# A change to a kernel

A Trainium2 kernel in raw Bass. Each change is traced through the code before it is run; then its result is given, and at the end why.

## The inputs

From the reference program:

~~~python
kernel_name = 'mk_cond_resid_d4_seqx_r8_055f47'
~~~

The reference program's inputs, by name, type and shape:

~~~text
x: float32 [8, 128, 512]
itok_B_2_6: int32 [8]
itok_B_1_7: int32 [8]
itok_B_0_23: int32 [8]
itok_Bx16_0_63: int32 [8, 16]
itok_B_207_1644: int32 [8]
L0_cond_W_gate: float32 [1376, 512]
L0_cond_W_up: float32 [1376, 512]
L0_cond_W_down: float32 [512, 1376]
L0_cond_A_gate: float32 [1, 16, 16, 512]
L0_cond_B_gate: float32 [1, 16, 1376, 16]
L0_cond_A_up: float32 [1, 16, 16, 512]
L0_cond_B_up: float32 [1, 16, 1376, 16]
L0_cond_A_down: float32 [1, 16, 16, 1376]
L0_cond_B_down: float32 [1, 16, 512, 16]
L1_cond_weight: float32 [512, 512]
L1_cond_bias: float32 [512]
L1_cond_lora_a_weights: float32 [8, 16, 512]
L1_cond_lora_b_weights: float32 [8, 512, 16]
L1_cond_scaling_factors: float32 [8]
L2_cond_W: float32 [512, 512]
L2_cond_b: float32 [512]
L2_cond_lora_As: float32 [32, 512, 16]
L2_cond_lora_Bs: float32 [32, 16, 512]
L3_cond_Wq: float32 [4096, 512]
L3_cond_Wk: float32 [1024, 512]
L3_cond_Wv: float32 [1024, 512]
L3_cond_Wo: float32 [512, 4096]
L3_cond_q_norm_w: float32 [128]
L3_cond_k_norm_w: float32 [128]
L3_cond_k_cache: float32 [64, 32, 8, 128]
L3_cond_v_cache: float32 [64, 32, 8, 128]
~~~

## The kernel

This version passes the check below. Parts that the changes do not touch are left out, as marked.

~~~python
from collections import namedtuple
from contextlib import ExitStack
import numpy as np
import concourse.bass as bass
from concourse import mybir
F32 = mybir.dt.float32
F32R = mybir.dt.float32r
I32 = mybir.dt.int32
F16 = mybir.dt.float16
ALU = mybir.AluOpType
ACT = mybir.ActivationFunctionType
AX = mybir.AxisListType
P = 128
B, S, H = 8, 128, 512
KT = H // P
R = 16
# ... lines 17 to 23 left out
D, HQ, HK = 128, 32, 8
REP = HQ // HK
# ... lines 26 to 30 left out
G = 2
NPAIR = HK // G
HP = G * REP
# ... lines 34 to 39 left out
FIRST = 1
ROUND = 1.5 * 2.0 ** 23
NRING = 8
BLOCK = 32
NCHUNK = 3 * KT + HP
PASSES = ((0, 0), (0, 1), (1, 0))
HALF = REP // 2
# ... lines 47 to 53 left out
    def value(self, back=0):
        return self.base + (self.n - back)
def build_program(nc, a):
# ... lines 57 to 61 left out
    with ctx:
# ... lines 63 to 66 left out
        bank = [ctx.enter_context(nc.psum_tensor(f"bank{i}", [P, 512], F32)) for i in range(2)]
# ... lines 68 to 246 left out
        def b_chunk(j):
            i = [j < e for _, e in B_TILES].index(True)
# ... lines 249 to 256 left out
        with nc.Block() as block:
            @block.sync
            def _(sp):
                pages_of, load_keys, load_rope, load_values, load_weights, turn_probs, run_attention = attention.sync(sp)
                def load_x(c):
                    for k in range(KT):
                        sp.dma_start(xT[:, k, half(c)], a["x_in"][:, k, half(c)]).then_inc(s_x[c * KT + k], 16)
# ... lines 264 to 267 left out
                def adapter_of(i, count):
                    held = [sp.alloc_register(f"adapter{i}_{b}") for b in range(B)]
                    sp.load(held, adapters[0:1, i, :])
                    return [sp.snap(r, donate=True, min_val=0, max_val=count - 1) for r in held]
                load_x(0)
                load_x(1)
                sp.wait_ge(s_small, 16)
                own = adapter_of(0, R)
                for b in range(B):
                    sp.dma_start(a_raw[:, b, :], a["a_gate_up"][bass.ds(own[b], 1)].rearrange("o p n -> (o p) n")).then_inc(s_araw, 16)
# ... lines 278 to 283 left out
                for j in range(2, FT):
                    sp.wait_ge(s_wlo0, 2 * (j - 1))
                    load_gate_up(j)
                    if j == 3:
                        for b in range(B):
                            sp.dma_start(ad_raw[:, b, :], a["a_down"][bass.ds(own[b], 1)].rearrange("o p n -> (o p) n")).then_inc(s_adraw, 16)
# ... lines 290 to 295 left out
                own = adapter_of(1, 8)
                sp.wait_ge(s_act, 2 * FT)
                for b in range(B):
                    sp.dma_start(flat(a12_raw[0][:, b], "k r"), a["a1"][bass.ds(own[b], 1)].rearrange("o p n -> (o p) n")).then_inc(s_a12[0], 16)
# ... lines 300 to 302 left out
                own = adapter_of(2, 32)
                for b in range(B):
                    sp.dma_start(flat(a12_raw[1][:, b], "k r"), a["a2"][bass.ds(own[b], 1)].rearrange("o p n -> (o p) n")).then_inc(s_a12[1], 16)
# ... lines 306 to 317 left out
                load_weights(0, 0, 6)
                sp.wait_ge(s_d, 2 * FT)
                load_weights(0, 6, NRING)
                sp.wait_ge(s_grp, 2 * KT)
                load_keys(0, 0, pages)
                load_weights(0, NRING, 3 * KT)
# ... lines 324 to 327 left out
                load_weights(0, 3 * KT, 4 * KT)
# ... lines 329 to 333 left out
                load_weights(0, 4 * KT, NCHUNK)
# ... lines 335 to 349 left out
            def _(pool):
                prepare, low_weights, number_keys, split_keys, clear_bias, run_attention = attention.gpsimd(pool)
# ... lines 352 to 379 left out
                low_weights(0, 0, 1)
                pool.wait_ge(s_tloh, 4)
                low_weights(0, 1, 3)
                pool.wait_ge(s_xl, 3 * KT)
                low_weights(0, 3, 7)
                pool.wait_ge(s_mask, 5)
                low_weights(0, 7, 9)
                pool.wait_ge(s_mask, 6)
                low_weights(0, 9, 11)
                pool.wait_ge(s_xl, 5 * KT)
                number_keys()
                low_weights(0, 11, 3 * KT)
# ... lines 392 to 400 left out
            def _(pe):
# ... lines 402 to 569 left out
            def _(act_e):
# ... lines 571 to 739 left out
            def _(dve):
# ... lines 741 to 1018 left out
def build_attention(nc, a, tensor, sem, bank, wide, tail, ident, seq_f, table, prime, ss, var, rs, nt, first_root, mx, nm, den, rden, rden_rows, q_scale,
# ... lines 1020 to 1028 left out
    w_ring = [place(32768 + i * 2048 if i < 6 else 151552 + (i - 6) * 2048, f"w_ring{i}", [P, H]) for i in range(NRING)]
# ... lines 1030 to 1033 left out
    pr_third = place(145408, "pr_third", [P, HALF, NK])
    pr = [pr_third[:, h, :] for h in range(HALF)] + [place(163840 + h * 2560, f"pr{REP + HALF + h}", [P, NK]) for h in range(HALF)]
    raw0, raw = (place(o, n, [P, REP, NK]) for n, o in (("first_raw", 135168), ("raw", 45056)))
    parts0, parts = ([place(o, f"{n}{i}", [P, 2, HALF, NK], F16) for i, o in enumerate(at)] for n, at in (("first_parts", (110592, 50176)), ("parts", (135168, 140288))))
    turned0 = place(82944, "turned0", [P, 2, HALF * JT, S], F16)
    turned = [[turned0[:, 0], turned0[:, 1]], [place(o, f"turned1_{i}", [P, HALF * JT, S], F16)[:, :, :] for i, o in enumerate((183296, 205824))]]
    turned_third = [place(145408 + i * 2560, f"turned_third{i}", [P, HALF * JT, S], F16)[:, :, :] for i in range(2)]
    spread = place(140288, "spread", [P, G, REP * S])
# ... lines 1042 to 1068 left out
    s_wl = [sem(f"weight_chunk_loaded{i}") for i in range(NRING)]
# ... lines 1070 to 1086 left out
    s_spread = sem("one_over_denominators_spread")
    s_norm = sem("values_normalised")
# ... lines 1089 to 1099 left out
    s_half = sem("probs_first_part_ready")
# ... lines 1101 to 1106 left out
    c_free = [sem(f"chunk_free{i}") for i in range(2)]
# ... lines 1108 to 1112 left out
    def weight_place(i, part):
        if i < KT:
            return wkvT[:, part, i, :]
        if i < 3 * KT:
            return wqT[i // KT - 1][:, part, i % KT, :]
        return woT[part][:, i - 3 * KT, :]
    def chunks_done(pair, count):
        return pair * NCHUNK + count
    def uses(slot):
        return len(range(slot, NCHUNK, NRING))
    def loaded(pair, i):
        return pair * (16 * uses(i % NRING)) + 16 * (i // NRING + 1)
    def room(pair, i):
        return chunks_done(pair, i - NRING + 1) if i >= NRING else chunks_done(pair - 1, i + NRING * (uses(i) - 1) + 1)
    EARLY = {"next": ((0, 1), (2,), (3, 4), (5, 6, 7)), "out": ((), (), (12, 13, 14), (15, 16, 17)), None: ((),) * 4}
    def late(extra, h, first_unit):
        if extra == "next":
            return [h + 8] if h < 4 else []
        if extra == "out" and first_unit:
            return [h + 17] if h < 3 else []
        return [h + 14] if extra == "out" and h in (4, 5) else []
    def chunk_pair(pair, extra):
        return pair + 1 if extra == "next" else pair
    k_pages = a["k_pages"]
# ... lines 1137 to 1143 stand in the diff
        done = min(max(b - THIRDS[0], 0), len(THIRDS)) if isinstance(b, int) else b - THIRDS[0]
        return done + pair * len(THIRDS)
    ROOT_STEPS = 12
    def second_queries_late(pair, b, front, back):
        if front and back and isinstance(b, int) and (b == 0 or pair == 0 and b == 1):
            return pair + 1
        return 0
    def turns(eng, turn):
        def before(n):
            return [n * TURN[i] + FRONT[i] - TURN[i] for i in range(2)]
        turn(0, 0, [0, 0], True, False, False, "out", False, True)
        turn(0, 1, before(1), True, True, False, None, True, True)
        for pair in range(NPAIR):
            if pair:
                turn(pair, 0, before(pair * B), True, True, True, None, True, True)
                turn(pair, 1, before(pair * B + 1), True, True, True, "out", True, True)
# ... lines 1160 to 1166 stand in the diff
    def head(h):
        i = h if h < REP else h + G
        return slice(i, i + 1)
    def gpsimd(pool):
        def prepare():
            for i, primed in enumerate((s_vs, s_pv, s_carry, c_free[0], c_free[1], t_free[0], t_free[1],
                                        s_sfree, s_o, s_yadd, s_rope, s_klo)):
                nc.gpsimd.memset(prime[:, i:i + 1], 0.0).then_inc(primed, FIRST)
            nc.gpsimd.memset(prime[:, 17:18], 0.0).then_inc(s_sfull, HP)
            nc.gpsimd.memset(rden[:, :], 1.0).then_inc(s_keyno, 1)
            nc.gpsimd.memset(tick[:, 1:3], 0.0).then_inc(s_keyno, 1)
            pool.wait_ge(s_keyno, 2)
        def number_keys():
            nc.gpsimd.iota(key_no[:, :], [[1, L]], base=0, channel_multiplier=0,
                           allow_small_or_imprecise_dtypes=True).then_inc(s_keyno, 1)
        def clear_bias():
            nc.gpsimd.memset(bias[:, L:NK], 0.0).then_inc(s_keyno, 1)
        CARRIES = 7
        THIRD_CARRIES = CARRIES + 2
        NCARRY = CARRIES * B + 2 * len(THIRDS)
        def carry(n):
            pool.wait_ge(s_carry, n + FIRST)
            nc.gpsimd.tensor_tensor(tick[:, 2:3], tick[:, 1:2], tick[:, 1:2], ALU.add).then_inc(s_carry, 1)
        def split_keys(u, n):
# ... lines 1191 to 1197 left out
                                    ALU.subtract).then_inc(s_klo, 1)
        def low_weights(pair, first, end):
            for i in range(first, end):
                pool.wait_ge(s_whi, chunks_done(pair, i + 1))
                nc.gpsimd.tensor_tensor(weight_place(i, 1), w_ring[i % NRING][:, :], weight_place(i, 0), ALU.subtract).then_inc(s_wlo, 1)
        def share_room(u, stored):
            if stored:
                pool.wait_ge(s_out, u * 16 - 16)
            nc.gpsimd.tensor_tensor(tick[:, 3:4], tick[:, 1:2], tick[:, 1:2], ALU.add).then_inc(s_yfree, 1)
        def add_share(u, b, n):
            pool.wait_ge(s_yadd, u + 1 + FIRST)
            carry(n)
            nc.gpsimd.dma_start(out[bass.ds(b, 1)].rearrange("o p h -> (o p) h"), y[:, :], accum_op=ALU.add).then_inc(s_out, 16)
        def split_values(u, n, high_too):
            if high_too:
                pool.wait_ge(s_vnew, u + 1)
                pool.wait_ge(s_v, u * (16 * NPP) + 16 * NPP)
                pool.wait_ge(s_pv, u * G + FIRST)
                carry(n)
                nc.gpsimd.tensor_copy(vt[0][:, :, :], v_raw[:, :, :]).then_inc(s_vhi, 1)
                pool.wait_ge(s_vhi, u + 1)
            else:
                pool.wait_ge(s_vhi, u + 1)
                carry(n)
# ... lines 1222 to 1227 stand in the diff
            if rest_too:
                make_rest(u, before, k, first_turn)
        def make_rest(u, before, k, first_turn):
            pool.wait_ge(s_half, u * 2 + before + (k + 1))
            src, dst = (raw0, parts0) if first_turn else (raw, parts)
            nc.gpsimd.tensor_tensor(dst[k][:, 1], src[:, k * HALF:(k + 1) * HALF, :], dst[k][:, 0], ALU.subtract).then_inc(s_rest[k], HALF)
        def halve_third(u, before, n):
            pool.wait_ge(s_exp, u * HP + 3 * HALF)
            for i in range(2):
                pool.wait_ge(s_turned[0][i], (u + before) * 16 + 16)
            carry(n)
            nc.gpsimd.tensor_copy(parts[0][:, 0], pr_third[:, :, :]).then_inc(s_half, 1)
            pool.wait_ge(s_half, u * 2 + before + 3)
            nc.gpsimd.tensor_tensor(parts[0][:, 1], pr_third[:, :, :], parts[0][:, 0], ALU.subtract).then_inc(s_rest[0], HALF)
        def low_turned_third(u, before, n):
            pool.wait_ge(s_turned[0][1], (u + before) * 16 + 32)
            pool.wait_ge(s_pv, u * G + 1 + FIRST)
            carry(n)
            nc.gpsimd.tensor_copy(prT[1][:, 0:HALF].rearrange("p h j q -> p (h j) q"), turned_third[1]).then_inc(s_tl, 1)
        def low_turned(u, before, n, k):
            pool.wait_ge(s_turned[k][1], (u if k else u + before) * 16 + 16)
            if k:
                pool.wait_ge(s_th[0], u + before + 1)
                pool.wait_ge(s_tl, u * 2 + before + 1)
            carry(n)
            nc.gpsimd.tensor_copy(prT[1][:, k * HALF:(k + 1) * HALF].rearrange("p h j q -> p (h j) q"), turned[k][1]).then_inc(s_tl, 1)
        def turn(pair, b, n, share, then_x, extra=None, rest_low=None, left=()):
            u = unit(pair, b)
            before = thirds(pair, b)
            own = chunk_pair(pair, extra)
            first_turn = extra and share is None
            if extra == "next":
                low_weights(own, 0, 2)
            if share is not None and not has_third(b - 1):
                add_share(u - 2, share, n)
                n = n + 1
            if not first_turn:
                pool.wait_ge(s_rope, u * G + G + FIRST)
                split_keys(u, n)
                n = n + 1
            if has_third(b - 1):
                low_turned_third(u - 1, thirds(pair, b - 1), n)
                add_share(u - 2, share, n + 1)
                n = n + 2
            if left:
                low_weights(0, *left)
            if extra == "next":
                low_weights(own, 2, 2 * KT)
            elif extra == "out" and not first_turn:
                low_weights(own, 3 * KT, 4 * KT - 1)
            if first_turn:
                pool.wait_ge(s_grp, 6 * KT)
                clear_bias()
            if not has_third(b - 1):
                share_room(u, share is not None)
            if extra == "out" and not first_turn:
                low_weights(own, 4 * KT - 1, 4 * KT + 1)
            if first_turn:
                rest_low(2)
                rest_low(3)
                pool.wait_ge(s_xl, 6 * KT)
                for i in (4, 7):
# ... lines 1290 to 1296 stand in the diff
                make_rest(u, before, 1, True)
                pool.wait_ge(s_x6, 16)
                pool.wait_ge(s_xs[1], 16 * 2)
                split_values(u, n + 2, False)
            else:
                split_values(u, n, not extra)
                halve(u, before, n + 1, 0, False, extra != "next")
# ... lines 1304 to 1309 stand in the diff
                if extra == "next":
                    pool.wait_ge(s_rest[1], u * HALF + HALF)
                    low_weights(own, 2 * KT, 3 * KT)
                elif extra == "out":
                    low_weights(own, 4 * KT + 1, NCHUNK)
# ... lines 1315 to 1346 stand in the diff
    def sync(sp):
        def pages_of(site, pair, b):
            held = [sp.alloc_register(f"page{site}_{pair}_{j}") for j in range(NPP)]
            sp.load(held, table[0:1, bass.ds(b, 1), :].rearrange("p b j -> p (b j)"))
            return [sp.snap(r, donate=True, min_val=0, max_val=PAGES - 1) for r in held]
        def load_keys(pair, b, pages, first=0, end=NPP):
            sp.wait_ge(s_klo, unit(pair, b) + FIRST)
            for j in range(first, end):
                page = pages[j]
                sp.dma_start(k_raw[:, j, :, :].rearrange("p g s -> p (g s)"),
                             k_pages[pair, bass.ds(page, 1)].rearrange("o d n -> (o d) n")).then_inc(s_k, 16)
        def load_rope(pair, b):
            sp.wait_ge(s_rope, unit(pair, b) * G + FIRST)
            sp.dma_start(rope[:, :, :].rearrange("p i d -> p (i d)"),
                         rope_scratch[bass.ds(b, 1)].rearrange("o p n -> (o p) n")).then_inc(s_ropel, 16)
        def load_values(pair, b, pages, first=0, end=NPP):
            sp.wait_ge(s_vs, unit(pair, b) + FIRST)
            for j in range(first, end):
                page = pages[j]
                i = j % (P // PSIZE)
                sp.dma_start(v_raw[i * PSIZE:(i + 1) * PSIZE, j // (P // PSIZE), :],
                             v_pages[pair, bass.ds(page, 1)].rearrange("o s n -> (o s) n")).then_inc(s_v, 16)
        def load_weights(pair, first, end):
            for i in range(first, end):
                if not isinstance(pair, int) or i >= NRING:
                    sp.wait_ge(s_wlo, room(pair, i))
                chunk = a["pair_weights"][pair * NCHUNK + i] if isinstance(pair, int) else a["pair_weights"][bass.ds(pair * NCHUNK + i, 1)].rearrange("o p n -> (o p) n")
                sp.dma_start(w_ring[i % NRING][:, :], chunk).then_inc(s_wl[i % NRING], 16)
        def turn_part(pair, b, k, i):
            u, before = unit(pair, b), thirds(pair, b)
            first_turn = isinstance(u, int) and u == 0
            src = parts0 if first_turn else parts
# ... lines 1379 to 1381 left out
            if first_turn and (k, i) == (0, 1):
                sp.wait_ge(s_x6, 16)
            if i:
                sp.wait_ge(s_rest[k], (u if k else u + before) * HALF + HALF)
# ... lines 1386 to 1389 left out
        def turn_third(pair, b):
            u, before = unit(pair, b), thirds(pair, b)
            sp.wait_ge(s_rest[0], (u + before) * HALF + 2 * HALF)
            for i in range(2):
                sp.sem_inc(s_seen, 1)
                sp.dma_start_transpose(turned_third[i], parts[0][:, i].rearrange("p h n -> p (h n)")).then_inc(s_turned[0][i], 16)
        def turn_probs(pair, b):
            for k, i in ((0, 0), (0, 1), (1, 0), (1, 1)):
                turn_part(pair, b, k, i)
        def load_unit(site, pair, b):
            pages = pages_of(site, pair, b)
            if has_third(b - 1):
                load_rope(pair, b)
                load_keys(pair, b, pages, 0, NPP - 2)
                turn_part(pair, b - 1, 0, 0)
                load_keys(pair, b, pages, NPP - 2)
                turn_part(pair, b - 1, 0, 1)
                turn_part(pair, b - 1, 1, 0)
                turn_part(pair, b - 1, 1, 1)
                load_values(pair, b, pages, 0, VALUES_FIRST)
                turn_third(pair, b - 1)
                load_values(pair, b, pages, VALUES_FIRST)
            else:
                load_rope(pair, b)
                load_keys(pair, b, pages, 0, KEYS_FIRST)
                turn_probs(pair, b - 1)
                load_keys(pair, b, pages, KEYS_FIRST)
# ... lines 1417 to 1432 stand in the diff
                load_rope(pair + 1, 0)
                load_keys(pair + 1, 0, pages, 0, KEYS_FIRST)
                turn_probs(pair, B - 1)
                load_keys(pair + 1, 0, pages, KEYS_FIRST)
                load_weights(pair + 1, 3 * KT, 4 * KT)
                load_values(pair + 1, 0, pages)
                load_weights(pair + 1, 4 * KT, NCHUNK)
                pages = pages_of(4, pair, 1)
                load_rope(pair + 1, 1)
                load_keys(pair + 1, 1, pages, 0, KEYS_FIRST)
                turn_probs(pair + 1, 0)
                load_keys(pair + 1, 1, pages, KEYS_FIRST)
                load_values(pair + 1, 1, pages)
# ... lines 1446 to 1452 stand in the diff
            sp.dma_start(w_ring[0][:, :], out[B - 1]).then_inc(s_last, 16)
            sp.wait_ge(s_lastadd, 1)
            sp.dma_start(out[B - 1], w_ring[1][:, :]).then_inc(s_laststored, 16)
            sp.wait_ge(s_laststored, 16)
        return pages_of, load_keys, load_rope, load_values, load_weights, turn_probs, run
    def tensor_engine(pe, rest):
        def turn(pair, b, before, front, back, share, extra, projected, ahead):
            n, u, w = unit(pair, b), unit(pair, b - 1), unit(pair, b - 2)
            full = [Count(c, before[i]) for i, c in enumerate(c_full)]
            def begin(i):
                pe.wait_ge(c_free[i], full[i].value() + FIRST)
            before_back, third = thirds(pair, b - 1), back and has_third(b - 1)
            first_turn = isinstance(b, int) and b == 0
            NPROD = KT * len(PASSES)
            AHEAD = [0] + [1 + 3 * h for h in range(HP - 1)] + [2 * NPROD]
            def project(i, w, first=0, count=NPROD, ready=None, x=xTb if back else xh[:, 0]):
                if first == 0:
                    begin(i)
                for step in range(first, first + count):
                    k, (x_part, w_part) = step // 3, PASSES[step % 3]
                    if ready is not None and step % 3 == 0:
                        pe.wait_ge(s_wlo, ready + k + 1)
                    last = nc.tensor.matmul(bank[i][:, :], x[:, x_part, k, :], w[:, w_part, k, :],
# ... lines 1476 to 1479 left out
            def project_ahead(first, end):
                if first == 0 and end:
                    pe.wait_ge(s_xt, n * 16 + 16)
                while first < end:
                    which, step = divmod(first, NPROD)
                    if which and step == 0 and second_queries_late(pair, b, front, back):
                        pe.wait_ge(s_second_root, second_queries_late(pair, b, front, back) * ROOT_STEPS)
                    count = min(end - first, NPROD - step)
                    project(*first_two[which], step, count, chunks_done(pair + 1, which * KT) if extra == "next" else None, xTb)
# ... lines 1489 to 1494 left out
            def probs_of(g, j):
                return [pr[i][:, j * P:(j + 1) * P] for i in range(HALF if third else 0, REP)]
# ... lines 1497 to 1535 left out
            elif front:
# ... lines 1537 to 1543 left out
            shares_first = share and first_turn
            if front and not shares_first:
                project(0, wqT[1], ready=chunks_done(pair, 2 * KT) if first_turn else None)
# ... lines 1547 to 1549 left out
            def output(place, of, h0, m):
# ... lines 1551 to 1555 left out
                for o_part, w_parts in ((0, (0, 1)), (1, (0,))):
                    if g and o_part:
                        pe.wait_ge(s_o, of * G + g + 1 + FIRST)
                    for h in range(h0, h0 + m):
                        if share and front and not o_part and (h == 0 or h > REP):
                            pe.wait_ge(s_wlo, chunks_done(pair, 0) if isinstance(b, int) and b < 2 else chunks_done(pair, 3 * KT + max(h, REP) + 1))
# ... lines 1562 to 1565 left out
            if share:
# ... lines 1567 to 1569 left out
            if front and shares_first:
                project(0, wqT[1], ready=chunks_done(pair, 2 * KT))
            if back and not front:
# ... lines 1573 to 1575 left out
            by_pairs = front and back and not share
            if front:
                pe.wait_ge(s_step, n * NSTEP + TURNED)
                transposes(1, [ra[:, i, :] for i in range(REP)])
            if back:
                pe.wait_ge(s_th[0], u + before_back + 1)
# ... lines 1582 to 1585 left out
                if by_pairs:
                    sums(0, range(JT), (0, 1), 0, 0, HALF)
                    pe.wait_ge(s_tl, u * 2 + before_back + 1)
                    sums(0, range(JT), (0,), 1, 0, HALF)
                    pe.wait_ge(s_th[1], u + 1)
                    sums(0, range(JT), (0, 1), 0, HALF)
                else:
                    highs = sums(0, range(JT), (0, 1), 0)
                low_heads = HALF if by_pairs else 0
                if third:
# ... lines 1596 to 1598 left out
                    pe.wait_ge(s_tl, u * 2 + before_back + 2)
                    sums(0, range(JT), (0,), 1).then_inc(s_pv, 1)
                    probs_wide(1, 1)
                elif front:
                    pe.wait_ge(s_tl, u * 2 + before_back + 2)
                    sums(0, (0, 1), (0,), 1, low_heads)
                    if not share or shares_first:
                        begin(0)
                    probs_wide(1, 0)
                else:
                    highs.then_inc(s_ph, 1)
                    pe.wait_ge(s_tl, u * 2 + before_back + 2)
                    sums(0, range(JT), (0,), 1).then_inc(s_pv, 1)
            if front:
                if not back:
                    rest.fourth_quarter()
                if not third:
                    pe.wait_ge(s_rope, n * G + 2 + FIRST)
                    transposes(0, [ra[:, REP + i, :] for i in range(G)])
            if back and front and not third:
                sums(0, (2, 3), (0,), 1, low_heads)
                probs_wide(1, 1)
            if front:
                transposes(1, [ra[:, REP + G + i, :] for i in range(REP)])
                rotated = full[1].value()
            if back and front:
                if not third:
                    sums(0, (JT - 1,), (0,), 1, low_heads).then_inc(s_pv, 1)
                transposes(0, probs_of(1, JT - 1))
            if third:
                pe.wait_ge(s_yadd, u + FIRST)
                pe.wait_ge(s_th[0], u + before_back + 2)
# ... lines 1631 to 1637 left out
                pe.wait_ge(s_tl, u * 2 + before_back + 3)
# ... lines 1639 to 1646 left out
            if back and not front:
                output(tail[0], u, 0, REP)
                output(tail[0], u, REP, REP).then_inc(s_y, 1)
            if front:
# ... lines 1651 to 1656 left out
                for h in range(HP):
                    if h == REP:
                        pe.wait_ge(c_free[1], rotated + FIRST)
# ... lines 1660 to 1667 left out
        turns(pe, turn)
    def scalar(act):
        ac = nc.scalar
        def high_weights(pair, i):
            act.wait_ge(s_wl[i % NRING], loaded(pair, i))
            ac.copy(weight_place(i, 0), w_ring[i % NRING][:, :]).then_inc(s_whi, 1)
        def turn(pair, b, before, front, back, share, extra, projected, ahead, rest):
            n, u, w = unit(pair, b), unit(pair, b - 1), unit(pair, b - 2)
            full0 = Count(c_full[0], before[0])
            before_front, before_back, third = thirds(pair, b), thirds(pair, b - 1), back and has_third(b - 1)
            first_head = HALF if third else 0
# ... lines 1679 to 1682 left out
            def load_x(b):
                act.dma_start(xTb[:, :, :, :].rearrange("p i k c -> p (i k c)").bitcast(F32),
                              x_scratch[bass.ds(b, 1)].rearrange("o p n -> (o p) n")).then_inc(s_xt, 16)
            def squares(i, h0, m):
# ... lines 1687 to 1693 left out
                last.then_inc(c_free[i], 1)
# ... lines 1695 to 1697 left out
            def high_probs(w):
                act.wait_ge(t_full[w], u + 1)
                if not front:
# ... lines 1701 to 1703 left out
            def high_turned_third():
                act.wait_ge(s_turned[0][0], (u + before_back) * 16 + 32)
                ac.copy(prT[0][:, 0:HALF].rearrange("p h j q -> p (h j) q"), turned_third[0]).then_inc(s_th[0], 1)
            def high_turned(of, before_it, k, first_probs):
                of_part = of if k else of + before_it
                act.wait_ge(s_turned[k][0], of_part * 16 + 16)
                act.wait_ge(s_rest[k], of_part * HALF + HALF)
                if k and first_probs:
                    act.wait_ge(s_turned[k][1], 16)
                ac.copy(prT[0][:, k * HALF:(k + 1) * HALF].rearrange("p h j q -> p (h j) q"), turned[k][0]).then_inc(s_th[k], 1)
            def copy_values(g):
                act.wait_ge(s_norm, u * G + g + 1)
# ... lines 1716 to 1738 left out
            def spread_shares():
                act.wait_ge(s_den, u * (16 * P // BLOCK) + 16 * P // BLOCK)
                act.wait_ge(s_turned[1][1], u * 16 + 16)
                act.dma_start(spread[:, :, :].rearrange("p g n -> p (g n)"),
                              share_scratch.rearrange("(o h) p -> o (h p)", o=1).to_broadcast([P, HP * P])).then_inc(s_spread, 16)
# ... lines 1744 to 1747 left out
                    act.wait_ge(s_vs, n + FIRST)
                    ac.copy(v_raw[:, LT, :], bank[0][:, G * D:2 * G * D]).then_inc(s_vnew, 1)
                else:
                    act.wait_ge(s_rope, n * G + FIRST)
                    ac.copy(qk[:, :, :], bank[0][:, G * D:2 * G * D].rearrange("p (h d) -> p h d", d=D)).then_inc(s_vheld, 1)
                act.wait_ge(s_rope, n * G + FIRST)
                if back:
                    act.wait_ge(s_o, u * G + 1 + FIRST)
                elif not first_unit:
                    act.wait_ge(m_free[0], B // 2)
                ac.copy(qk[:, :, :] if first_unit else keys_in_psum, bank[0][:, 0:G * D].rearrange("p (h d) -> p h d", d=D)).then_inc(s_kc, 1)
                act.wait_ge(s_kc, n + 1)
                squares(0, REP, G)
            def copy_share():
                act.wait_ge(s_yfree, n)
                act.wait_ge(s_y, w + 1)
                ac.copy(y[:, :], tail[1][:, :]).then_inc(s_yadd, 1)
            shares_first = share and front and isinstance(b, int) and b == 0
            if projected:
                full0.n += 1
            elif front:
                new_keys_values(n, True)
                rest.token(2)
            if front:
# ... lines 1772 to 1777 stand in the diff
                    high_turned(u, before_back, 1, True)
                if shares_first:
                    high_turned(u, before_back, 1, False)
                    store_shares()
                    copy_share()
                arrive()
                squares(0, REP + G, REP)
                if not back:
                    act.wait_ge(s_xs[0], 16 * BLK)
                if ahead and not third:
                    load_x((b + 1) % B if isinstance(b, int) else b + 1)
                if not back:
                    for i in range(3 * KT, 4 * KT + 1):
                        high_weights(pair, i)
            if back and not shares_first:
                store_shares()
# ... lines 1794 to 1804 stand in the diff
                if back:
                    act.wait_ge(s_tl, u * 2 + before_back + 2)
# ... lines 1807 to 1814 stand in the diff
            if third:
                high_probs(1)
            if front:
                high(1, 3, qT[:, 1, :], bank[1][:, :])
            if back:
                if not third:
                    high_probs(1)
                act.wait_ge(c_full[0], before[0] + (4 if front else 1))
                ac.copy(prT[0][:, first_head:, JT - 1, :], bank[0][:, 0:heads_there * S].rearrange("p (h q) -> p h q", h=heads_there)).then_inc(s_phi, 1)
                early(3)
                copy_values(0)
            if front and back and extra:
                high_values()
            if back and not front:
                copy_values(1)
            if not back:
                rest.updated()
            if front:
                for h in range(HP):
# ... lines 1834 to 1840 stand in the diff
                    if not back and h == REP:
                        for i in range(2):
                            act.wait_ge(m_full[i], B // 2)
                        act.wait_ge(s_xl, 6 * KT)
                        high_values()
# ... lines 1846 to 1852 stand in the diff
                act.wait_ge(s_x5, 16)
        def first_rope():
            ac.copy(rope[:, :, :], rope_all[:, 0].rearrange("p i j d -> p (i j) d")).then_inc(s_ropel, 16)
        def run(rest):
            turns(act, lambda *args: turn(*args, rest))
        return high_weights, first_rope, run
    def vector(dve, rest):
        v = nc.vector
        half = D // 2
        def turn(pair, b, before, front, back, share, extra, projected, ahead):
            n, u = unit(pair, b), unit(pair, b - 1)
            before_front, third = thirds(pair, b), back and has_third(b - 1)
            first_head = HALF if third else 0
            heads_there = REP - first_head
            full1 = Count(c_full[1], before[1])
            at = Count(s_step, n * NSTEP)
            def then(ins):
                at.inc(ins)
                dve.wait_ge(s_step, at.value())
            def arrive():
                full1.n += 1
                dve.wait_ge(c_full[1], full1.value())
            if back:
                spare = wide[1][:, 0:(REP + G) * D].rearrange("p (h d) -> p h d", d=D)
# ... lines 1877 to 1879 left out
            late = second_queries_late(pair, b, front, back)
            at_second = Count(s_second_root, late * ROOT_STEPS - ROOT_STEPS) if late else None
# ... lines 1882 to 1900 left out
            def first_root_of(heads):
                for _ in inverse_root(heads, (x_[:, heads], root[:, heads]), then):
                    pass
            second = slice(REP + G, NH)
            second_root = inverse_root(second, [bank[1][:, i * REP:(i + 1) * REP] for i in range(2)], then_second)
# ... lines 1906 to 1918 left out
            def low_probs(w):
                if not front or third:
# ... lines 1921 to 1925 left out
            def low_new():
                dve.wait_ge(s_phi, u * 3 + 3)
                v.tensor_tensor(prT[1][:, first_head:, JT - 1, :], bank[0][:, 0:heads_there * S].rearrange("p (h q) -> p h q", h=heads_there),
                                prT[0][:, first_head:, JT - 1, :], ALU.subtract).then_inc(c_free[0], 1)
            def rest_of(h):
                dve.wait_ge(s_half, n * 2 + before_front + (h // HALF + 1))
                of, whole = (parts, raw) if back else (parts0, raw0)
                first, second = (of[h // HALF][:, i, h % HALF, :] for i in range(2))
                v.tensor_tensor(second, whole[:, h, :], first, ALU.subtract).then_inc(s_rest[h // HALF], 1)
            def halves(t):
                return t.rearrange("p (c k) -> p c k", c=2)
            def low(nth, i, dst, src, high_part):
                dve.wait_ge(s_high, n * NHIGH + nth)
                v.tensor_tensor(dst, src, high_part, ALU.subtract).then_inc(c_free[i], 1)
# ... lines 1940 to 1955 left out
            def normalise(g):
                dve.wait_ge(s_pv, u * G + g + 1 + FIRST)
                dve.wait_ge(s_spread, u * 16 + 16)
                v.tensor_tensor(tail[g][:, :], tail[g][:, :], spread[:, g, :], ALU.mult).then_inc(s_norm, 1)
# ... lines 1960 to 1962 left out
            if front:
# ... lines 1964 to 1969 left out
            else:
                dve.wait_ge(c_free[0], before[0] + 2 + FIRST)
                rotate(REP + G, REP, ((REP + G, REP, 0, second_q),)).then_inc(s_rope, 1)
            if front:
                if late:
                    dve.wait_ge(c_free[0], before[0] + 1 + FIRST)
                    dve.wait_ge(c_free[1], before[1] + 1 + FIRST)
                    first_root_of(slice(0, REP + G))
                else:
                    dve.wait_ge(c_free[0], before[0] + 2 + FIRST)
# ... lines 1980 to 1982 left out
                if late:
                    dve.wait_ge(c_free[0], before[0] + 2 + FIRST)
# ... lines 1985 to 1991 left out
                    rest.update(3)
                if not back:
                    mask_keys()
                    dve.wait_ge(s_keyno, 4)
            if back:
                low_probs(0)
            if third:
                low_probs(1)
            if front:
                low(3, 1, qT_low[:, 1, :], bank[1][:, :], qT[:, 1, :])
            if back:
                if not third:
                    low_probs(1)
                low_new()
                if front:
                    mask_keys()
                normalise(0)
                if not front:
                    low_values(0)
                    normalise(1)
                    low_values(1)
                    dve.wait_ge(s_last, 16)
                    dve.wait_ge(s_y, u + 1)
# ... lines 2015 to 2027 stand in the diff
                        low_values(1)
                    if not back and h < 2:
# ... lines 2030 to 2038 stand in the diff
                    if back and not ahead and h == HP - 1:
                        for i in range(HALF, REP):
                            rest_of(i)
                assert at.n == NSTEP, at.n
        dve.wait_ge(s_keyno, 3)
        turns(dve, turn)
    return Attention(sync, gpsimd, tensor_engine, scalar, vector)
_NAMES = ["itok_Bx16_0_63", "itok_B_207_1644",
          "L1_cond_bias", "L1_cond_scaling_factors", "L2_cond_b",
          "L3_cond_q_norm_w",
          "L3_cond_k_norm_w"]
def laid_out(inputs):
    def get(name):
        return np.asarray(inputs[name])
    def features(w):
        w = np.pad(w, [(0, 0)] * (w.ndim - 1) + [(0, FP - F)])
        return w
    arrays = {n: get(n) for n in _NAMES}
    arrays["adapter_numbers"] = np.concatenate([get(n) for n in ("itok_B_2_6", "itok_B_1_7", "itok_B_0_23")])
    arrays["x_in"] = get("x").reshape(NT, KT, P).transpose(2, 1, 0)
    gate, up = (features(get(f"L0_cond_{n}").T).reshape(KT, P, FT, P).transpose(2, 1, 0, 3) for n in ("W_gate", "W_up"))
    arrays["w_gate_up"] = np.stack([gate, up], axis=2)
    arrays["w_down"] = features(get("L0_cond_W_down")).T.reshape(FT, P, H)
# ... lines 2062 to 2075 left out
    arrays["k_pages"] = get("L3_cond_k_cache").reshape(PAGES, PSIZE, NPAIR, G, D).transpose(2, 0, 4, 3, 1).reshape(NPAIR, PAGES, D, G * PSIZE)
    arrays["v_pages"] = get("L3_cond_v_cache").reshape(PAGES, PSIZE, NPAIR, G * D).transpose(2, 0, 1, 3).reshape(NPAIR, PAGES, PSIZE, G * D)
    pairs = []
    for pair in range(NPAIR):
# ... lines 2080 to 2096 left out
~~~

## The check

Each version is built for the chip and then run in the instruction-level simulator with its race detector on. The run must end, and the outputs must be finite and agree with the reference within bounds. A version can fail by a data race, a semaphore race, a deadlock, NaN or inf, wrong values, a read of memory that it has not written, or a refusal by the build. The simulator fills memory that was never written with NaN and refuses most reads of bytes that still belong to an earlier tile.

## Change 1, to the kernel above

~~~diff
--- before.py
+++ after.py
@@ -1137,7 +1137,7 @@
     v_pages = a["v_pages"]
     def unit(pair, b):
         return pair * B + b
-    THIRDS = range(2, 6)
+    THIRDS = range(2, 7)
     def has_third(b):
         return b in THIRDS if isinstance(b, int) else True
     def thirds(pair, b):
@@ -1160,7 +1160,6 @@
             turn(pair, 2, before(pair * B + 2), True, True, True, None, True, True)
             with eng.Fori(0, len(THIRDS) - 1) as last:
                 turn(pair, last + 3, before(last + (pair * B + 3)), True, True, True, None, True, True)
-            turn(pair, 6, before(pair * B + 6), True, True, True, None, True, True)
             more = pair + 1 < NPAIR
             turn(pair, B - 1, before(pair * B + B - 1), True, True, True, "next" if more else None, True, more)
         turn(NPAIR, 0, before(NPAIR * B), False, True, True, None, False, False)
@@ -1222,6 +1221,8 @@
             nc.gpsimd.tensor_tensor(vt[1][:, :, :], v_raw[:, :, :], vt[0][:, :, :], ALU.subtract).then_inc(s_vs, 1)
         def halve(u, before, n, k, first_turn, rest_too):
             pool.wait_ge(s_exp, u * HP + HALF * (k + 1))
+            if k and not first_turn:
+                pool.wait_ge(s_norm, u * G)
             carry(n)
             src, dst = (raw0, parts0) if first_turn else (raw, parts)
             nc.gpsimd.tensor_copy(dst[k][:, 0], src[:, k * HALF:(k + 1) * HALF, :]).then_inc(s_half, 1)
@@ -1290,7 +1291,7 @@
                     nc.gpsimd.dma_start(x_scratch[i], xh[:, i].rearrange("p i k c -> p (i k c)").bitcast(F32)).then_inc(s_xs[1], 16)
                 pool.wait_ge(s_init[0], 16 * BLK)
                 pool.wait_ge(s_step, u * NSTEP + MASKED)
-                halve(u, before, n, 0, True, False)
+                halve(u, before, n, 0, True, True)
                 for i in range(2):
                     pool.wait_ge(m_full[i], B // 2)
                 halve(u, before, n + 1, 1, True, False)
@@ -1304,6 +1305,8 @@
                 if has_third(b - 1):
                     share_room(u, True)
                 halve(u, before, n + 2, 1, False, then_x is not None and extra != "next")
+                if left:
+                    low_weights(own, left[1], NCHUNK)
                 if has_third(b):
                     halve_third(u, before, n + 3)
                     n = n + 1
@@ -1315,32 +1318,30 @@
             low_turned(u, before, n + 3, 0)
             low_turned(u, before, n + 4, 1)
             if first_turn:
-                low_weights(own, 3 * KT, 4 * KT)
+                low_weights(own, 3 * KT, LEFT[0])
                 pool.wait_ge(s_init[1], 16 * BLK)
-                low_weights(own, 4 * KT, LEFT[0])
-        LEFT = (NCHUNK - 2, NCHUNK)
+        LEFT = (4 * KT - 1, NCHUNK - 2)
         MASKED = NSTEP
         def run(rest_low):
             turn(0, 0, 1, None, 1, "out", rest_low)
             turn(0, 1, 6, None, 2, left=LEFT)
             BEGUN = 12
             LOOP = BEGUN + CARRIES + 1
-            SIXTH = LOOP + THIRD_CARRIES * (len(THIRDS) - 1)
-            SEVENTH = SIXTH + CARRIES + 1
+            SEVENTH = LOOP + THIRD_CARRIES * (len(THIRDS) - 1)
+            AFTER = SEVENTH + CARRIES + 1
             def middle(pair):
                 turn(pair, 2, pair * NCARRY + BEGUN, 0, 3)
                 with pool.Fori(0, len(THIRDS) - 1) as b:
                     turn(pair, b + 3, b * THIRD_CARRIES + (pair * NCARRY + LOOP), b + 1, b + 4)
-                turn(pair, 6, pair * NCARRY + SIXTH, 4, 7)
             with pool.Fori(0, NPAIR - 1) as pair:
                 middle(pair)
                 turn(pair, B - 1, pair * NCARRY + SEVENTH, B - 3, 0, "next")
-                turn(pair + 1, 0, pair * NCARRY + (SEVENTH + CARRIES), B - 2, 1)
-                turn(pair + 1, 1, pair * NCARRY + (SEVENTH + 2 * CARRIES), B - 1, 2, "out")
+                turn(pair + 1, 0, pair * NCARRY + AFTER, B - 2, 1)
+                turn(pair + 1, 1, pair * NCARRY + (AFTER + CARRIES), B - 1, 2, "out")
             pair = NPAIR - 1
             middle(pair)
             turn(pair, B - 1, pair * NCARRY + SEVENTH, B - 3, None)
-            n = pair * NCARRY + (SEVENTH + CARRIES)
+            n = pair * NCARRY + AFTER
             add_share(NPAIR * B - 2, B - 2, n)
             pool.wait_ge(s_out, 16 * (NPAIR * B - 1))
         return prepare, low_weights, number_keys, split_keys, clear_bias, run
@@ -1417,16 +1418,19 @@
                 load_values(pair, b, pages)
         KEYS_FIRST = 11
         VALUES_FIRST = 7
+        WEIGHTS_FIRST = 5
         def run():
             for pair in range(NPAIR - 1):
                 load_unit(7, pair, 2)
-                with sp.Fori(0, len(THIRDS)) as b:
+                with sp.Fori(0, len(THIRDS) - 1) as b:
                     load_unit(2, pair, b + 3)
                 pages = pages_of(6, pair, B - 1)
                 load_keys(pair, B - 1, pages)
                 load_rope(pair, B - 1)
                 turn_probs(pair, B - 2)
-                load_weights(pair + 1, 0, NRING)
+                load_weights(pair + 1, 0, WEIGHTS_FIRST)
+                turn_third(pair, B - 2)
+                load_weights(pair + 1, WEIGHTS_FIRST, NRING)
                 load_values(pair, B - 1, pages)
                 load_weights(pair + 1, NRING, 3 * KT)
                 pages = pages_of(3, pair, 0)
@@ -1446,7 +1450,6 @@
             load_unit(8, NPAIR - 1, 2)
             with sp.Fori(0, len(THIRDS)) as b:
                 load_unit(5, NPAIR - 1, b + 3)
-            load_unit(9, NPAIR - 1, B - 1)
             turn_probs(NPAIR - 1, B - 1)
             sp.wait_ge(s_wlo, chunks_done(NPAIR, 0))
             sp.wait_ge(s_out, 16 * (NPAIR - 1) * B)
@@ -1772,6 +1775,8 @@
                 act.wait_ge(s_q0, n + 1)
                 squares(1, 0, REP)
                 if back and not share:
+                    high_turned(u, before_back, 0, True)
+                if back and not share:
                     act.wait_ge(s_vheld, 1)
                     act.wait_ge(s_vs, n + FIRST)
                     ac.copy(v_raw[:, LT, :], qk[:, :, :].rearrange("p h d -> p (h d)")).then_inc(s_vnew, 1)
@@ -1794,11 +1799,12 @@
                 if share or not front:
                     high_turned(u, before_back, 1, False)
                 if third and ahead:
-                    load_x(b + 1)
+                    load_x((b + 1) % B if isinstance(b, int) else b + 1)
             early(0)
             if share and not shares_first:
                 copy_share()
-            if back and not third:
+            spread_late = front and (third or not share)
+            if back and not spread_late:
                 spread_shares()
             early(1)
             if front:
@@ -1807,8 +1813,9 @@
                 high(1, 2, qT[:, 0, :], bank[1][:, :])
                 early(2)
                 high(0, 3, kT[:, :, L:NK], bank[0][:, 0:G * S].rearrange("p (g c) -> p g c", g=G))
+            if back and spread_late:
+                spread_shares()
             if third:
-                spread_shares()
                 high_turned_third()
             if back:
                 high_probs(0)
@@ -1834,7 +1841,7 @@
                     for i in late(extra, h, not back):
                         high_weights(chunk_pair(pair, extra), i)
                     exponential(h)
-                    if back and h == 0:
+                    if back and h == (REP if second_queries_late(pair, b, front, back) else 0):
                         copy_values(1)
                     if not back and h in (1, 3):
                         rest.token(h + 3)
@@ -1846,7 +1853,8 @@
                     if ahead and h == REP + 1:
                         full0.n = (TURN if back else FRONT)[0]
                         new_keys_values(n + 1)
-                high_turned(n, before_front, 0, not back)
+                if back:
+                    high_turned(n, before_front, 0, False)
             if not back:
                 act.wait_ge(s_x6, 16)
                 act.wait_ge(s_xs[1], 16 * 2)
@@ -2015,13 +2023,14 @@
                     v.tensor_tensor(w_ring[1][:, :], tail[0][:, :], w_ring[0][:, :], ALU.add).then_inc(s_lastadd, 1)
             if front:
                 for h in range(HP):
+                    if late and h == 0:
+                        dve.wait_ge(c_free[1], before[1] + 3 + FIRST)
                     mask_max(h)
-                    if back and h == 0:
+                    if back and h == (3 if late else 0):
                         normalise(1)
-                    if late and h < 4:
-                        if h == 0:
-                            dve.wait_ge(c_free[1], before[1] + 3 + FIRST)
-                        next(second_root, None)
+                    if late:
+                        for _ in range((1, 1, 2)[h] if h < 3 else 0):
+                            next(second_root, None)
                     if back and h == (5 if late else 1):
                         low_values(0)
                     if back and h == (6 if late else 3):
@@ -2030,9 +2039,6 @@
                         rest.low_x(h)
                     if not back and h in (2, 4):
                         rest.token(h + 3)
-                    if not back and h == HALF + 1:
-                        for i in range(HALF):
-                            rest_of(i)
                     if extra == "next" and h == REP + 1:
                         for i in range(REP):
                             rest_of(i)
~~~

### Trace

1. Hunks in order.
 - `THIRDS` becomes 2..6, length 5; it feeds `has_third`, `thirds` and `NCARRY`.
 - `turns` drops the separate turn 6.
 - `halve` gains `pool.wait_ge(s_norm, u * G)` for k=1, for `parts[1]`.
 - Pool first turn: `halve(..., 0, True, True)` now runs `make_rest` (parts0[0], s_rest[0]).
 - Pool: chunks left[1].. follow halve 1, `LEFT` becomes (15, 18), carry numbers are redone.
 - SP: loop lengths, `turn_third(pair, B - 2)`, weights split at 5, `load_unit(9)` dropped.
 - ACT: unit 0's `high_turned` k=0 moves to turn 1; `load_x` wraps; `spread_late`; `copy_values(1)` at h=4 when late; the end-of-turn `high_turned` only if back.
 - DVE: the c_free[1] wait precedes mask_max(0), `normalise(1)` at h=3 when late, root steps 1,1,2, `rest_of` of unit 0 heads 0,1 removed.

2. Turn coverage. Other engines: turn 2, `Fori(0, 4)` gives 3..6, then 7. SP for early pairs: `load_unit(7, pair, 2)`, a loop for 3..6, then unit 7 by hand. SP last pair: `Fori(0, len(THIRDS))` gives 3..7, which replaces site 9. Thirds are turned for 2..5 in the loop and 6 by `turn_third(pair, B - 2)`; in the last pair b-1 runs 2..6. Each unit is served once.

3. Counts of thirds. `thirds(pair, 7)` = min(5, 5) + 5·pair; `thirds(pair, 6)` = 4 + 5·pair. For pair 0, unit 6: `turn_third` waits s_rest[0] ≥ (6+4)·2+4 = 24. Completed: units 0..6 give 14, thirds 2..6 give 10, total 24. s_turned[0] for that third ends at (6+4)·16+32 = 192: 7 units plus 5 thirds, 12·16 = 192. s_tl before it is 14+4, and PE waits 12+4+3 = 19. These agree.

4. Carries. Turn 0 uses 1..5, turn 1 uses 6..11, BEGUN is 12. Turn 2 has seven plus `halve_third`: 8, LOOP is 20. Turns 3..6 have split_keys, low third, share, values, three halves, two lows: 9 each, SEVENTH is 56. Turn 7 has a low third but no `halve_third`: 8, AFTER is 64. Turns 0 and 1 of the next pair take 7 each, reaching 78. NCARRY + BEGUN = 56+10+12 = 78. The final `add_share` uses AFTER. The chain closes.

5. Can turn 7 with a third lock? Pool starts with `low_weights(own, 0, 2)`, needing ACT's `early(0)`, needing chunks 0 and 1. SP issues those before `turn_third`, after `turn_probs(pair, 6)`, which from Pool needs only turn 6. ACT's `early(2)` takes chunks 3 and 4, both before `turn_third` on SP. `early(3)` takes 5..7, after `high_turned_third`; SP loads them after `turn_third`, whose wait is met by Pool's turn 6. Pool's `low_turned_third` needs s_pv of g=0; the printed PE line for this needs s_tl +2, from turn 6. `low_weights(own, 2, 8)` then follows ACT's `early(3)`. No cycle is seen.

6. Weight ring. `load_weights(pair + 1, 0, 5)` has a Python int pair, so i < 8 has no wait. Does anything order it after pair 0's chunk 19? Pool's low weights up to 20 are finished in turn 1; SP has passed transposes that wait on s_rest increments from later Pool turns, and the carry waits link those. Each low part waited for s_whi, so ACT's read is covered. The split at 5 only delays slots 5..7.

7. Left-over chunks. Turn 0: 12..14. Turn 1: 15..17, then 18, 19 after halve 1. ACT makes high parts 12..16, then h+17 for h<3, all in turn 0. PE first asks in turn 2: `chunks_done(pair, 3 * KT + max(h, REP) + 1)`, 17 up to 20, all met by Pool's turn 1. SP's chunk 19 needs room 12, met before turn 0's halves.

8. `spread` lies at 140288..144384 and `parts[1]` at 140288..145408. With `normalise(1)` moved after mask_max(3), exp 3 no longer proves the read of spread complete. The new wait asks s_norm ≥ 2u; unit u-1 ends at (u-1)·2+2 = 2u. That orders both reads before halve 1 writes. Can it lock? normalise(1) needs s_pv, already required by Pool's value work in most turns, and s_spread, which ACT issues before its exponentials. Neither needs halve 1 of the same turn.

9. Reverse direction: does spread's DMA overwrite `parts[1]` being transposed? `spread_shares` waits s_turned[1][1] ≥ u·16+16, and the preceding `high_turned` k=1 waits s_turned[1][0]. The Trainium skill's page on DMA says only the full completion count shows landed data; these are full counts, so reads are finished. In turn (0,1), `high_turned(u, before_back, 1, True)` precedes it. raw0 heads 2,3 (140288..145408) were read by `make_rest` before that transpose. Closed.

10. Late spread in turn (0,1): share False, front True, so it goes after `high(0, 3)`. DVE's first need is `normalise(0)`, after the low parts of those highs. The third turns already follow this order with the same consumers. Turn 7 now joins them.

11. Unit 0's rest of k=0. `make_rest` waits s_half ≥ 1, writes parts0[0][:,1], and adds HALF=2; SP waits 2. The removed DVE block added 1 twice. The write is 113152..115712 and now happens as soon as exp 1 is in. The lines that say who held those bytes earlier are left out; the first half of the same tile is guarded by s_init[0] and MASKED just before.

12. Moved `high_turned` for unit 0. Pool's turn 0 `low_turned` k=1 waits s_th[0] ≥ 1, now from ACT's turn 1. Before it ACT needs s_q0 ≥ 2 and bank 1 of unit 1. Printed PE work for turn 1 before that is a projection with `ready` None, so no Pool chunk is needed; PE needs the unit 1 keys split on Pool only for scores. The s_q0 producer is left out. PE's s_th[0] wait comes after its projections. No cycle in the printed lines; s_th[0] still rises once for unit 0.

13. DVE late turns. c_free[1] ≥ before+3+FIRST is awaited after `low(3, 1, ...)`, which itself frees bank 1, so moving it ahead of mask_max(0) adds no new dependency. Root steps total 1+1+2 = 4, as before, ending at h=2, before mask_max(4) and before PE's second projection ahead (AHEAD reaches 13 at h=4). normalise(1) at 3, ACT's copy_values(1) after exp 4, low_values(0) at 5, low_values(1) at 6: each follows its source. ACT's `new_keys_values` at h=5 waits s_o for g=0, which DVE gives at h=5 without further ACT work.

14. `load_x((b + 1) % B)`: b=7 gives 0, loop values give at most 7. The last turn has ahead False, so none is issued. Unit 7's rest is on DVE in both forms: `extra == "next"` gives all four heads; the last pair has Pool for k=0 and DVE for 2,3. rest_of waits s_half, which follows Pool's unit 6 increment, so the mixed incrementers of s_rest are ordered.

15. Weighing: counts for the fifth third, carries and chunks all agree. The riskiest new access is halve 1 writing `parts[1]` over `spread`, closed by `pool.wait_ge(s_norm, u * G)`. Remaining doubt lies in the earlier write of parts0[0]'s low half and the unseen s_q0 producer. The forecast is a pass.

Verdict before the run: it passes the check (chance of passing: 82 in 100).

### Result

The version passed the check.

## Why change 1 passed

A near version failed with a data race:

~~~text
RaceCondition: Single-core race (core 0)
WRITE(parts1) without proper synchronization with prior op READ(spread) which is DVE instruction #376, but this WRITE is only synchronized with DVE instructions through #375.
Prior Instruction I-13797 : DVE TensorTensor wait:S[one_over_denominators_spread]>=16 out=[dt.float32@tail1_set:[[512, 128], [1, 512]]] in=[dt.float32@tail1_set:[[512, 128], [1, 512]], dt.float32@spread_set+512:[[1024, 128], [1, 512]]] op=AluOpType.mult  update:S[values_normalised]++1
Current Instruction I-3569 :  PL TensorCopy out=[dt.float16@parts1_set:[[2560, 128], [1, 1280]]] in=[dt.float32@raw_set+1280:[[2560, 128], [1, 1280]]]  update:S[probs_first_part_ready]++1
~~~

From that version to this one:

~~~diff
--- before.py
+++ after.py
@@ -1222,4 +1222,6 @@
         def halve(u, before, n, k, first_turn, rest_too):
             pool.wait_ge(s_exp, u * HP + HALF * (k + 1))
+            if k and not first_turn:
+                pool.wait_ge(s_norm, u * G)
             carry(n)
             src, dst = (raw0, parts0) if first_turn else (raw, parts)
~~~

`parts[1]` (140288 to 145408) lies over `spread` (140288 to 144384). `halve` with k=1 writes `parts[1]`, while `normalise(1)` on DVE reads `spread`. In late turns this change moves `normalise(1)` from h == 0 to h == 3, after `mask_max(3)`. `halve` waits for `s_exp` at `u * HP + HALF * (k + 1)`, the fourth exponential. With the old place, `mask_max(1)` to `mask_max(3)` came after the read, so that wait proved it. The change also moves ACT's `copy_values(1)`, which waits for `s_norm`, from after exponential 0 to after exponential 4 in late turns. With both moved, nothing printed ties exponential 3 to the read, and the read, which now follows `mask_max(3)`, can still be open.

The near version lacks `pool.wait_ge(s_norm, u * G)`, and its message names this pair. I-13797 reads `spread_set+512`, the g=1 half, with a spread wait of 16, so u=0 there, which is turn (0, 1). I-3569 writes `parts1`. Pool was synchronized with DVE only through #375, and the read is #376. In turn (0, 1) Pool's u is 1, so the added wait asks for 2, exactly the two `normalise` increments of unit 0. In general unit u-1 ends at 2u.

The rule is the message's: a write on one compute engine needs a wait that covers another compute engine's earlier read of the same bytes. The pass is a simulator result; a chip was not run.

The trace in hindsight. The forecast was right. Step 8 decided it: it computed the overlap, saw that "exp 3 no longer proves the read of spread complete", and closed it with 2u. The near run confirms that reasoning.

Step 14 is false in "Unit 7's rest is on DVE in both forms": in the last pair `halve` gets `extra != "next"` as True for k=0, so Pool makes that half, as the same step then says.

The other numbers recount: 24, 192, 19, 56, 64 and 78. Steps 11 and 12 left the earlier holder of the low half of `parts0[0]` and the `s_q0` producer to left-out lines; the pass settles both for the simulator. Step 13 took the `s_o` increment at h=5 from lines left out.

To carry over. When a read of a buffer that shares bytes with another is moved later in an engine's loop, check whether the overwriting engine's wait still follows from that read, or only from an instruction now ahead of it.
